# A change to a kernel

A Trainium2 kernel in raw Bass. Each change is traced through the code before it is run; then its result is given, and at the end why.

## The inputs

From the reference program:

~~~python
kernel_name = 'mk_conv_preact_d1_conv_nchw768_r2_e411df'
_drawn_inputs = setup_inputs
def setup_inputs(seed: int=0):
    np.random.seed(seed)
    _w = jnp.asarray
    def _rec_inputs():
        import jax
        import jax.numpy as jnp
        _gk = jax.random.key(seed)
        x = -0.0002221 + 1 * jax.random.normal(jax.random.fold_in(_gk, 1), (32, 384, 32, 32), jnp.float32)
        return x
    x = _rec_inputs()
    def _L0_conv_setup():
        import jax, jax.numpy as jnp
        import numpy as np
        DIM = 384
        HEADS = 12
        B, C, H, W = (32, DIM, 32, 32)
        key = jax.random.key(seed)
        k1, k2, k3, k4 = jax.random.split(key, 4)
        x = jax.random.normal(k1, (B, C, H, W), dtype=jnp.float32)
        scale = 1.0 / np.sqrt(DIM)
        qkv_w = jax.random.normal(k2, (DIM, DIM), dtype=jnp.float32) * scale
        temp = jnp.ones((HEADS, 1), dtype=jnp.float32)
        out_w = jax.random.normal(k3, (DIM, DIM), dtype=jnp.float32) * scale
        out_b = jax.random.normal(k4, (DIM,), dtype=jnp.float32) * 0.01
        return {'x': x, 'qkv_w': qkv_w, 'temp': temp, 'out_w': out_w, 'out_b': out_b}
    _L0_conv_all = _L0_conv_setup()
    _L0_conv_in = {k: v for k, v in _L0_conv_all.items() if k in ('qkv_w', 'temp', 'out_w', 'out_b')}
    del _L0_conv_all
    return {'x': x, 'L0_conv_qkv_w': _L0_conv_in['qkv_w'], 'L0_conv_temp': _L0_conv_in['temp'], 'L0_conv_out_w': _L0_conv_in['out_w'], 'L0_conv_out_b': _L0_conv_in['out_b']}
def setup_inputs(seed=0):
    import zlib
    import numpy as np
    out = dict(_drawn_inputs(seed))
    spreads = {'L0_conv_temp': (1.0, 0.6)}
    factors = {'L0_conv_out_b': 6.263}
    for name, (base, spread) in spreads.items():
        noise = np.random.default_rng([zlib.crc32(name.encode()), seed]).standard_normal(out[name].shape)
        drawn = base * np.exp(spread * noise) if base else spread * noise
        out[name] = jnp.asarray(drawn.astype(out[name].dtype))
    for name, factor in factors.items():
        out[name] = (out[name] * factor).astype(out[name].dtype)
    return out
~~~

## The kernel

This version passes the check below. Parts that the changes do not touch are left out, as marked.

~~~python
from contextlib import ExitStack
import concourse.bass as bass
from concourse import mybir
ALU = mybir.AluOpType
ACT = mybir.ActivationFunctionType
F32 = mybir.dt.float32
F32R = mybir.dt.float32r
AX_X = mybir.AxisListType.X
P = 128
GROUPS = 32
GN_EPS = 1e-5
NORM_FLOOR = 1e-12
SUM_FLOOR = 1e-8
SLOTS = 4
BANK = 512
QUAD = 32
(GN_MEASURED, GN_AGGREGATED, GN_LOGGED, GN_SEEDED, GN_SCALED, GN_RESIDUE, GN_ROOTED, GN_STEPS) = range(1, 9)
# ... lines 18 to 24 stand in the diff
TILE_STEPS = 5
class Image:
    def __init__(self, number, slot):
        self.number, self.slot = number, slot % SLOTS
    def __add__(self, n):
        return Image(self.number + n, self.slot + n)
    def __sub__(self, n):
        return self + -n
    def follows(self, n):
        return not isinstance(self.number, int) or self.number >= n
    def counts(self, each, more=0):
        return self.number * each + more
    def of(self, dram):
        known = isinstance(self.number, int)
        return dram[self.number] if known else dram[bass.ds(self.number, 1)].squeeze(0)
FIRST = Image(0, 0)
def conv_attention(nc, x, qkv_w, temp, out_w, out_b, y):
    B, C, H, W = x.shape
    N = H * W
    HEADS = temp.shape[0]
    D = C // HEADS
    T = C // P
    HPT = P // D
    HALVES = N // BANK
# ... lines 49 to 52 left out
    x_img = x.rearrange("b (p t) h w -> b p (t h w)", t=T)
    y_img = y.rearrange("b (p t) h w -> b p (t h w)", t=T)
    with ExitStack() as ctx:
        def sb(name, shape, dt=F32):
            return ctx.enter_context(nc.sbuf_tensor(name, shape, dt))
        def pb(name, shape):
            return ctx.enter_context(nc.psum_tensor(name, shape, F32))
        def sem(name):
            return ctx.enter_context(nc.semaphore(name))
        X = sb("X", [P, SLOTS, T * N])
        XN = sb("XN", [P, T, N])
        XH = sb("XH", [P, T, N], F32R)
        XL = sb("XL", [P, T, N], F32R)
        WV = sb("WV", [P, 2, T, N])
        WS = sb("WS", [P, 2, T, N])
        UH = sb("UH", [P, T, N], F32R)
        UL = sb("UL", [P, T, N], F32R)
        W1H = sb("W1H", [P, T, C], F32R)
        W1L = sb("W1L", [P, T, C], F32R)
# ... lines 72 to 75 left out
        ones = sb("ones", [P, P])
# ... lines 77 to 79 left out
        bias = sb("bias", [P, T])
        stats = sb("stats", [P, T * HALVES, 6])
# ... lines 82 to 96 left out
        inv = sb("inv", [P, 2, T])
        headsum = sb("headsum", [P, T, QUAD])
        smax = sb("smax", [P, BLOCKS])
# ... lines 100 to 105 stand in the diff
        pick = sb("pick", [P, T, HEADS])
        pi_tot = sb("pi_tot", [P, T])
        dots = sb("dots", [P, 4, T])
        stats_dram = nc.dram_tensor("stats_rows", [P, T * HALVES * 6], F32).ap()
        pi_dram = nc.dram_tensor("pi", [HEADS, BLOCKS * QUADS * (QUAD + 1)], F32).ap()
        acc = pb("acc", [P, T, N])
        spread_ps = pb("spread_ps", [P, 2, BANK])
        scores = spread_ps[:, 1]
        ST = scores[:, N // QUADS:2 * N // QUADS].rearrange("p (b h) -> p b h", h=QUAD)
        EX = scores[:, 0:BLOCKS * HEADS].rearrange("p (b h) -> p b h", h=HEADS)
# ... lines 116 to 123 stand in the diff
        w2_loaded = sem("w2_loaded")
        consts_loaded = sem("consts_loaded")
# ... lines 126 to 133 left out
        weights_hi = sem("weights_hi")
        weights_lo = sem("weights_lo")
        w2_copied = sem("w2_copied")
        w2_lo = sem("w2_lo")
        mm_gn = sem("mm_gn")
        xh_read = sem("xh_read")
        gn_step = sem("gn_step")
# ... lines 141 to 143 left out
        xh_done = sem("xh_done")
        xl_done = sem("xl_done")
        m1_done = sem("m1_done")
# ... lines 147 to 151 left out
        exp_done = sem("exp_done")
        pi_written = [sem(f"pi_written_{t}") for t in range(T)]
# ... lines 154 to 163 stand in the diff
        y_done = sem("y_done")
# ... lines 165 to 171 stand in the diff
        minus_w2 = WV[:, 1].rearrange("p t n -> p (t n)")[:, 0:T * C].rearrange("p (t c) -> p t c", t=T)
        mixed_w2 = WS[:, 1].rearrange("p t n -> p (t n)")[:, 0:T * C]
        def has(j):
            return not isinstance(j.number, int) or 0 <= j.number < B
# ... lines 176 to 184 stand in the diff
            return (T * TILE_STEPS if j.follows(1) else 0) + TILE_STEPS * t + steps
        def scale_of(t):
            return dots[:, 3, t:t + 1]
        def wait_weighed(eng, j, t):
            if by_tiles(j):
                eng.wait_ge(tile_step, tile_steps(j, t, TILE_STEPS))
            else:
                eng.wait_ge(u_step, j.counts(U_STEPS, ATTENDED + t + 1))
        def in_blocks(tile):
            return tile.rearrange("p (b n) -> p b n", n=QUAD)
        def norm_of(j):
            return norm[:, j.slot % 2, 0:1], norm[:, j.slot % 2, 1:2]
        def w_tile(j, t):
# ... lines 198 to 203 stand in the diff
            return X[:, j.slot, t * N:(t + 1) * N]
        def write_stats(eng, j):
            if has(j):
                eng.wait_ge(gn_step, j.counts(GN_STEPS, GN_MEASURED))
                if j.follows(BY_MATMUL + 1):
                    eng.wait_ge(stats_gathered, j.counts(16, -16 * BY_MATMUL))
                eng.dma_start(stats_dram, stats[:].rearrange("p k s -> p (k s)")).then_inc(stats_written, 16)
        def gather_stats(eng, j):
            if has(j):
                eng.wait_ge(gn_step, j.counts(GN_STEPS, GN_AGGREGATED - GN_STEPS))
                eng.wait_ge(stats_written, j.counts(16, 16 - 16 * BY_MATMUL))
# ... lines 215 to 217 left out
        def pipeline(eng, step, first, last):
            loop_first, loop_end = 2, B - 2
            assert (loop_end - loop_first) % SLOTS == 0
            for i in range(first, loop_first):
                step(Image(i, i))
            with eng.Fori(loop_first, loop_end - SLOTS + 1, SLOTS) as i:
                for k in range(SLOTS):
                    step(Image(i + k, loop_first + k))
            for i in range(loop_end, last + 1):
                step(Image(i, i))
        block = ctx.enter_context(nc.Block())
        @block.sync
        def _(sp):
            def load(j):
                if has(j):
# ... lines 233 to 241 stand in the diff
                load(Image(j, j))
            def store(j):
                if has(j):
                    sp.wait_ge(y_done, j.counts(T, T))
                    sp.dma_start(j.of(y_img), X[:, j.slot, :]).then_inc(y_stored, 16)
            def store_part(j, begin, end, finished):
                sp.wait_ge(y_done, j.counts(T, finished))
                columns = slice(begin, end)
                sp.dma_start(j.of(y_img)[:, columns], X[:, j.slot, columns]).then_inc(y_stored, 16)
            def spread_pi(j):
                if has(j):
                    sp.wait_ge(sm_step, j.counts(SM_STEPS, SM_STEPS))
                    tiles = range(1 if by_pe(j) else 0, T)
                    for t in tiles:
                        rows = pi_dram[t * HPT:(t + 1) * HPT].rearrange("h (b q n) -> q (h b) n", b=BLOCKS, q=QUADS)
                        sp.dma_start(rows, PIT[:, t, :]).then_inc(pi_written[t], 16)
                    for t in tiles:
                        sp.wait_ge(pi_written[t], rows_moved(j, t, 16))
                        heads = pi_dram[t * HPT:(t + 1) * HPT].unsqueeze(0)\
                            .to_broadcast([D, HPT, BLOCKS * QUADS * (QUAD + 1)])
                        sp.dma_start(PIB[:, t].rearrange("p b n -> p (b n)"), heads).then_inc(pi_spread[t], 16)
            def step(i):
                if not i.follows(2):
# ... lines 265 to 267 left out
                if has(i - 2) and has(i + 2):
                    sp.wait_ge(y_stored, (i - 2).counts(16, 16))
                    load(i + 2)
                spread_pi(i)
            step(FIRST)
# ... lines 273 to 285 stand in the diff
            pool.memset(head_mask[:], 0.0).then_inc(masks_step, 1)
            pool.wait_ge(masks_step, 2)
# ... lines 288 to 290 left out
            pool.tensor_copy(mixed_w2.rearrange("p (m d h) -> p m d h", d=D, h=HPT),
                             raw_w2.rearrange("p (m h d) -> p m d h", d=D, h=HPT)).then_inc(w2_mixed, 1)
            def x_lo(j, t):
                if has(j) and j.follows(1):
                    pool.wait_ge(xn_done, j.counts(T, t + 1))
                    pool.wait_ge(xh_done, j.counts(T, t + 1))
                    pool.wait_ge(m1_done, j.counts(T))
                    pool.tensor_tensor(XL[:, t, :], XN[:, t, :], XH[:, t, :].bitcast(F32),
                                       ALU.subtract).then_inc(xl_done, 1)
            def step(i):
# ... lines 301 to 303 left out
            pool.wait_ge(xh_done, T)
            pool.wait_ge(xl_done, T - 1)
            pool.tensor_tensor(XL[:, T - 1, :], XN[:, T - 1, :], XH[:, T - 1, :].bitcast(F32),
                               ALU.subtract).then_inc(xl_done, 1)
            for k in range(T):
                pool.wait_ge(w2_copied, k + 1)
                pool.tensor_tensor(W2L[:, k, :], minus_w2[:, k, :], W2H[:, k, :].bitcast(F32),
# ... lines 311 to 318 stand in the diff
        @block.scalar
        def _(act):
            act.dma_start(temp_row[:], temp.rearrange("h a -> a h")).then_inc(consts_loaded, 16)
            act.dma_start(bias[:], out_b.rearrange("(p t) -> p t", t=T)).then_inc(consts_loaded, 16)
            def group_seeds(j):
                if has(j):
                    act.wait_ge(gn_step, j.counts(GN_STEPS, GN_AGGREGATED))
                    act.activation(log_var[:], group_mv[:, 1:2], ACT.Ln, bias=gn_eps[:]).then_inc(gn_step, 1)
                    act.wait_ge(gn_step, j.counts(GN_STEPS, GN_LOGGED))
                    act.activation(seed[:], log_var[:], ACT.Exp, scale=-0.5).then_inc(gn_step, 1)
# ... lines 329 to 340 left out
            def u_hi(j, t):
                if has(j):
                    wait_weighed(act, j, t)
                    if j.follows(1):
                        act.wait_ge(m2_done, j.counts(T))
                        act.wait_ge(ul_done[t], j.counts(1))
                    act.activation(UH[:, t, :], w_tile(j, t), ACT.Copy).then_inc(uh_done, 1)
# ... lines 348 to 357 left out
            def keep_w(i, t):
                if has(i):
                    act.wait_ge(m1_done, i.counts(T, t + 1))
                    if not i.follows(2) and i.follows(1):
                        act.wait_ge(w2_lo, T)
                    if i.follows(2):
                        act.wait_ge(uh_done, i.counts(T, t + 1 - 2 * T))
                        act.wait_ge(ul_done[t], i.counts(1, -1))
                    act.activation(w_tile(i, t), acc[:, t, :], ACT.Copy).then_inc(w_kept, 1)
            def normalise(j, t):
                if has(j):
# ... lines 369 to 371 left out
                    act.activation(XN[:, t, :], x_tile(j, t), ACT.Identity, bias=shift_j,
                                   scale=rstd_j).then_inc(xn_done, 1)
            def x_hi(j, t):
                if has(j):
                    rstd_j, shift_j = norm_of(j)
                    act.wait_ge(gn_step, j.counts(GN_STEPS, GN_STEPS))
                    if j.follows(1):
                        act.wait_ge(m1_done, j.counts(T))
                        act.wait_ge(xl_done, j.counts(T, t + 1 - T))
                    act.activation(XH[:, t, :], x_tile(j, t), ACT.Identity, bias=shift_j,
                                   scale=rstd_j).then_inc(xh_done, 1)
# ... lines 383 to 386 left out
            def widen_heads(j):
                act.wait_ge(heads_kept, pe_spread(j))
                if j.follows(1):
                    act.wait_ge(u_step, (j - 1).counts(U_STEPS, 1))
                act.activation(wide_heads(j).rearrange("p (b d h) -> p b d h", b=BLOCKS, d=D),
                               pi_heads[:].unsqueeze(2).to_broadcast([P, BLOCKS, D, HPT]), ACT.Copy)\
                    .then_inc(heads_widened, 1)
            def step(i):
# ... lines 395 to 418 left out
            def first_steps():
                zero, one, two = FIRST, FIRST + 1, FIRST + 2
# ... lines 421 to 425 left out
                keep_w(zero, 1)
                keep_w(zero, 2)
                act.wait_ge(xn_done, one.counts(T, T - 1))
                normalise(one, T - 1)
                exponentials(zero)
                widen_heads(zero)
                totals(zero)
                u_hi(zero, 0)
                act.wait_ge(w_kept, one.counts(T, 1))
# ... lines 435 to 463 stand in the diff
                columns1 = raw_w1.rearrange("p o (c k) -> p k o c", k=T)
                columns2 = mixed_w2.rearrange("p (m o c) -> p o m c", m=T, o=T)
                for k in ks:
                    for m in range(T):
                        raw = columns1[:, k, m, :] if k < T else columns2[:, k - T, m, :]
                        if k < T:
                            into = turned(k)[:, m * P:(m + 1) * P].rearrange("p (d h) -> p h d", h=HPT)
                        else:
                            into = turned(k)[:, m * P:(m + 1) * P]
                        last = pe.transpose(into, raw, identity[:])
                    last.then_inc(weights_turned, 1)
            def idle_turns(into, count):
                for _ in range(count):
                    pe.matmul(into, ones[:], ones[:], start=True, stop=True)
            def group_means(j):
                pe.wait_ge(groups_set, 2)
                pe.wait_ge(mm_gn, j.counts(MM_VARIANCES, MM_AGGREGATED))
                pe.matmul(small[:, 0:1], group_mean[:], part_mv[:, 0:1], start=True, stop=True).then_inc(mm_gn, 1)
            def group_variances(j):
                pe.wait_ge(mm_gn, j.counts(MM_VARIANCES, MM_SPREAD))
                pe.matmul(small[:, 1:2], group_mean[:], spread[:], start=True, stop=True).then_inc(mm_gn, 1)
            def term(out, m, left, right, n, k):
                w, r = left[n == 1], right[n == 2]
                for h in range(HALVES):
                    last = pe.matmul(out[:, h * BANK:(h + 1) * BANK], w[:, k, m * P:(m + 1) * P],
# ... lines 489 to 491 left out
            def product(out, m, left, right, before, inside):
                order = [(n, k) for k in range(T) for n in (0, 1)] + [(2, k) for k in range(T)]
                for n, k in order:
# ... lines 495 to 497 left out
                    last = term(out, m, left, right, n, k)
# ... lines 499 to 510 left out
            def second_product(j, t, inside):
                def before(n, k):
                    if t == 0 and n == 0:
                        pe.wait_ge(uh_done, j.counts(T, k + 1))
                    if t == 0 and n == 2:
                        pe.wait_ge(ul_done[k], j.counts(1, 1))
                pe.wait_ge(squared, (j + 1).counts(T, t + 1))
                pe.wait_ge(w_kept, (j + 1).counts(T, t + 1))
                product(acc[:, t, :], t, (W2H, W2L), (UH, UL), before, inside).then_inc(m2_done, 1)
            def opening_product(i, order, between):
                for t, ns in order:
                    if ns == (0, 1) and i.follows(1):
                        pe.wait_ge(squared, i.counts(T, t + 1 - T))
                        pe.wait_ge(w_kept, i.counts(T, t + 1 - T))
                    for k in range(T):
                        if not i.follows(1) and (t, ns, k) == (0, (0, 1), 0):
                            pe.wait_ge(first_half, 1)
                            for h in range(HALVES):
# ... lines 529 to 539 stand in the diff
                            last = term(acc[:, t, :], t, (W1H, W1L), (XH, XL), n, k)
                        if t == T - 1 and ns == (0, 1):
                            last.then_inc(xh_read, 1)
                        elif ns == (2,) and k == T - 1:
                            last.then_inc(m1_done, 1)
                        for other in between.get((t, ns, k), ()):
                            other()
            def product_by_k(j):
# ... lines 548 to 560 stand in the diff
                for t, k in lower if j.follows(1) else sorted(lower, key=lambda tk: tk[1]):
                    if t == 0:
                        pe.wait_ge(ul_done[k], j.counts(1, 1))
                    last = term(acc[:, t, :], t, (W2H, W2L), (UH, UL), 2, k)
                    if k == T - 1:
                        last.then_inc(m2_done, 1)
            def head_sums(i):
                if not has(i):
# ... lines 569 to 571 left out
                if i.follows(1):
                    pe.wait_ge(sm_step, i.counts(SM_STEPS))
                for t in range(T):
                    for q in range(QUADS):
                        block_q = square_tile(i, t).rearrange("p (b q r) -> p q b r", q=QUADS, r=QUAD)[:, q]
# ... lines 577 to 582 stand in the diff
                for b in range(BLOCKS):
                    last = pe.transpose(spread_ps[:].rearrange("p k n -> p (k n)")[:, b * P:(b + 1) * P],
                                        wide_heads(j)[:, b * P:(b + 1) * P], identity[:])
# ... lines 586 to 599 stand in the diff
            pe.matmul(temp_ps, ones[0:1, :], temp_row[0:1, :], start=True, stop=True).then_inc(temp_spread, 1)
            idle_turns(acc[:, T - 1, 0:P], IDLE_TURNS[0])
            group_means(FIRST)
# ... lines 603 to 605 left out
            group_variances(FIRST)
            turn_weights(range(1, T))
            idle_turns(acc[:, T - 1, 0:P], IDLE_TURNS[1])
            def turn_w2():
                pe.wait_ge(w2_mixed, 1)
                pe.wait_ge(temp_kept, 1)
# ... lines 612 to 618 stand in the diff
                             (2, hi, 0): [lambda: group_means(FIRST + 1)],
                             (2, hi, 1): [lambda: group_variances(FIRST + 1)]})
            opening_product(FIRST + 1, [(0, hi), (1, hi), (2, hi), (0, lo), (1, lo), (2, lo)],
# ... lines 622 to 629 stand in the diff
        @block.vector
        def _(dve):
            def at_channels(out, per_head):
                return dve.tensor_tensor(out, head_mask[:, :, 0:HEADS],
                                         per_head.unsqueeze(1).to_broadcast([P, T, HEADS]), ALU.mult)
            dve.memset(ones[:], 1.0).then_inc(ones_set, 1)
            dve.memset(gn_eps[:], GN_EPS).then_inc(ones_set, 1)
            def weights_lower(ks):
                for k in ks:
                    dve.wait_ge(weights_hi, k + 1)
                    dve.scalar_tensor_tensor(W1L[:, k, :], turned(k), 1.0, W1H[:, k, :].bitcast(F32), ALU.mult,
                                             ALU.subtract).then_inc(weights_lo, 1)
            def chain(semaphore, base):
                done = [0]
                def link(instruction, follows=True):
                    done[0] += 1
                    instruction.then_inc(semaphore, 1)
# ... lines 647 to 666 stand in the diff
            def part_spreads(j):
                dve.wait_ge(mm_gn, j.counts(MM_VARIANCES, MM_MEANS))
                dve.tensor_scalar(offset[:], small[:, 0:1], part_mv[:, 0:1], None, ALU.subtract).then_inc(mm_gn, 1)
                dve.wait_ge(mm_gn, j.counts(MM_VARIANCES, MM_OFFSET))
                dve.tensor_scalar(spread[:], offset[:], offset[:], part_mv[:, 1:2], ALU.mult, ALU.add)\
                    .then_inc(mm_gn, 1)
            def moments_kept(j):
                dve.wait_ge(mm_gn, j.counts(MM_VARIANCES, MM_VARIANCES))
                dve.tensor_copy(group_mv[:], small[:, 0:2]).then_inc(gn_step, 1)
            def group_moments(j):
                if has(j):
                    dve.wait_ge(stats_gathered, j.counts(16, 16 - 16 * BY_MATMUL))
                    dve.memset(wait_cell[:], 0.0)
                    dve.bn_aggr(group_mv[:], gathered[:]).then_inc(gn_step, 1)
# ... lines 681 to 700 left out
            def keep_w(i, t):
                dve.wait_ge(m1_done, i.counts(T, t + 1))
                dve.wait_ge(w2_lo, T)
                dve.tensor_copy(w_tile(i, t), acc[:, t, :]).then_inc(w_kept, 1)
            def x_hi(j, t):
                rstd_j, shift_j = norm_of(j)
                dve.wait_ge(gn_step, j.counts(GN_STEPS, GN_STEPS))
                dve.wait_ge(xh_read, j.counts(T, t + 1 - T))
                dve.wait_ge(xl_done, j.counts(T, t + 1 - T))
                dve.tensor_scalar(XH[:, t, :], x_tile(j, t), rstd_j, shift_j, ALU.mult, ALU.add).then_inc(xh_done, 1)
# ... lines 711 to 728 left out
            def softmax_shift(j):
# ... lines 730 to 735 left out
                link(dve.tensor_tensor(SE[:], ST[:, :, 0:HEADS],
                                       smax[:].unsqueeze(2).to_broadcast([P, BLOCKS, HEADS]), ALU.subtract),
                     follows=False)
            def softmax_divide(j):
                if not has(j):
# ... lines 741 to 743 left out
                link(dve.tensor_reduce(ssum[:], EX, AX_X, ALU.add))
                link(dve.reciprocal(srec[:], ssum[:]))
# ... lines 746 to 751 stand in the diff
                    for t in range(T):
                        if j.follows(2) or rows_moved(j, t) > 0:
                            dve.wait_ge(pi_written[t], rows_moved(j, t))
                link(dve.transpose(PIT[:, :, 0:QUAD], scores[:, P:P + HEADS * BLOCKS]))
                link(dve.tensor_reduce(PIT[:, :, QUAD], PIT[:, :, 0:QUAD], AX_X, ALU.add), follows=False)
            def dot(j, t):
                if has(j):
# ... lines 759 to 761 left out
                    dve.tensor_tensor_reduce(in_blocks(square_tile(j, t)), PIB[:, t, :, 0:QUAD],
                                             in_blocks(square_tile(j, t)), 1.0, 0.0,
                                             ALU.mult, ALU.add, dots[:, 0, t:t + 1]).then_inc(u_step, 1)
            def attention(j, k):
                total, dot_all, both, inverse = pi_tot[:], dots[:, 0], dots[:, 1], dots[:, 2]
# ... lines 767 to 778 left out
                done.then_inc(u_step, 1)
            def weigh(j, t):
                if has(j):
                    dve.wait_ge(u_step, j.counts(U_STEPS, ATTENDED))
                    dve.wait_ge(w_kept, j.counts(T, t + 1))
                    dve.scalar_tensor_tensor(in_blocks(w_tile(j, t)), in_blocks(w_tile(j, t)), dots[:, 3, t:t + 1],
                                             PIB[:, t, :, 0:QUAD], ALU.mult, ALU.mult).then_inc(u_step, 1)
            def attend_tile(j, t, within=()):
                total, dot_t, both, inverse = pi_tot[:, t:t + 1], dots[:, 0, t:t + 1], dots[:, 1, t:t + 1], dots[:, 2, t:t + 1]
                base = tile_steps(j, t, 0)
                if t == 0 and by_pe(j):
# ... lines 790 to 798 stand in the diff
                    dot(j, t)
                    dve.tensor_reduce(total, PIB[:, t, :, QUAD], AX_X, ALU.add).then_inc(tile_step, 1)
                for other in within:
                    other()
                dve.wait_ge(tile_step, base + 1)
                dve.wait_ge(u_step, j.counts(U_STEPS, t + 1))
                dve.scalar_tensor_tensor(both, total, SUM_FLOOR, dot_t, ALU.add, ALU.add).then_inc(tile_step, 1)
                dve.wait_ge(tile_step, base + 2)
                dve.reciprocal(inverse, both).then_inc(tile_step, 1)
                dve.wait_ge(tile_step, base + 3)
                dve.scalar_tensor_tensor(scale_of(t), total, SUM_FLOOR, inverse, ALU.add, ALU.mult).then_inc(tile_step, 1)
                dve.wait_ge(tile_step, base + 4)
# ... lines 811 to 827 stand in the diff
                    finish_half(j, 2, h)
            def u_lo(j, t):
                if has(j):
                    dve.wait_ge(uh_done, j.counts(T, t + 1))
                    wait_weighed(dve, j, t)
                    if j.follows(1):
                        dve.wait_ge(m2_done, j.counts(T))
                    dve.tensor_tensor(UL[:, t, :], w_tile(j, t), UH[:, t, :].bitcast(F32),
                                      ALU.subtract).then_inc(ul_done[t], 1)
            def finish(j, t):
                if not has(j):
                    return
                dve.wait_ge(m2_done, j.counts(T, t + 1))
                dve.scalar_tensor_tensor(x_tile(j, t), acc[:, t, :], bias[:, t:t + 1], x_tile(j, t),
                                         ALU.add, ALU.add).then_inc(y_done, 1)
            def step(i):
# ... lines 844 to 860 left out
                group_stats(i + 2, [0])
                softmax_shift(i)
# ... lines 863 to 868 stand in the diff
                              AX_X, ALU.add).then_inc(groups_set, 1)
            dve.wait_ge(groups_set, 1)
            dve.tensor_scalar(group_mean[:].rearrange("p (g k) -> p g k", k=PER_GROUP),
                              spans[:].unsqueeze(2).to_broadcast([P, P // PER_GROUP, PER_GROUP]),
                              1.0 / PER_GROUP, None, ALU.mult).then_inc(groups_set, 1)
            group_stats(FIRST, range(T))
            part_moments(FIRST)
            def head_columns(t):
                dve.tensor_reduce(head_mask[:, t, t * HPT:(t + 1) * HPT],
                                  identity[:].rearrange("p (d h) -> p h d", h=HPT), AX_X, ALU.add).then_inc(heads_set, 1)
# ... lines 879 to 884 left out
            dve.wait_ge(temp_spread, 1)
            at_channels(pick[:], temp_ps).then_inc(temp_kept, 1)
# ... lines 887 to 893 stand in the diff
                x_lo(FIRST, t)
            one, two, three = FIRST + 1, FIRST + 2, FIRST + BY_MATMUL
# ... lines 896 to 922 stand in the diff
            dve.memset(wait_cell[:], 0.0).then_inc(u_step, U_STEPS - T)
            softmax_shift(one)
            group_norm(two)
            softmax_divide(one)
            for t in range(T):
# ... lines 928 to 934 stand in the diff
    import numpy as _np
    import concourse.bacc as _bacc
# ... lines 937 to 949 left out
~~~

## The check

Each version is built for the chip and then run in the instruction-level simulator with its race detector on. The run must end, and the outputs must be finite and agree with the reference within bounds. A version can fail by a data race, a semaphore race, a deadlock, NaN or inf, wrong values, a read of memory that it has not written, or a refusal by the build. The simulator fills memory that was never written with NaN and refuses most reads of bytes that still belong to an earlier tile. The race detector takes semaphore waits and drains, with what follows from them, as order. Queue order serves between TensorE's matmuls and transposes, except in the row-tile case below; on another engine it does not order a compute instruction's write after an earlier compute instruction's read, whatever the distance. It also counts as data races, when nothing orders them, two engines on one PSUM bank and 32-partition quadrant, reads included; two matmuls from different row tiles of one tiling mode into one bank and quadrant; and two Pool instructions in which different Q7 cores both read or both write the same 16 partitions, the cores being counted from each operand's start partition. A wait on an engine's compute instruction covers its earlier compute instructions. Most reads of SBUF or PSUM bytes last written under another tensor's name are refused, padding included.

## Change 1, to the kernel above

~~~diff
--- before.py
+++ after.py
@@ -18,7 +18,7 @@
 MM_AGGREGATED, MM_MEANS, MM_OFFSET, MM_SPREAD, MM_VARIANCES = range(1, 6)
 BY_MATMUL = 3
 HEADSUM_STEPS = 3
-IDLE_TURNS = (4, 4, 15)
+IDLE_TURNS = (4, 4)
 SM_SHIFTED, SM_STEPS = 3, 8
 ATTENDED = 3 + 4
 U_STEPS = ATTENDED + 3
@@ -100,6 +100,7 @@
         SE = sb("SE", [P, BLOCKS, HEADS])
         ssum = sb("ssum", [P, BLOCKS])
         srec = sb("srec", [P, BLOCKS])
+        pi_part = sb("pi_part", [P, HPT])
         pi_heads = sb("pi_heads", [P, BLOCKS, HPT])
         PIT = sb("PIT", [P, T, QUAD + 1])
         PIB = sb("PIB", [P, T, BLOCKS * QUADS, QUAD + 1])
@@ -116,8 +117,9 @@
         PI = scores[:, P:P + HEADS * BLOCKS].rearrange("p (h b) -> p h b", h=HEADS)
         small = spread_ps[:, 0]
         temp_ps = scores[:, C:C + HEADS]
-        first_loaded = [sem(f"first_loaded_{k}") for k in range(T * HALVES)]
+        first_loaded = [sem(f"first_loaded_{t}") for t in range(T)]
         first_half = sem("first_half")
+        second_hi = sem("second_hi")
         x_loaded = sem("x_loaded")
         y_stored = sem("y_stored")
         w1_loaded = sem("w1_loaded")
@@ -154,10 +156,12 @@
         pi_spread = [sem(f"pi_spread_{t}") for t in range(T)]
         u_step = sem("u_step")
         tile_step = sem("tile_step")
+        tile_held = sem("tile_held")
         heads_kept = sem("heads_kept")
         heads_widened = sem("heads_widened")
         rows_spread = sem("rows_spread")
         totals_kept = sem("totals_kept")
+        totals_spread = sem("totals_spread")
         uh_done = sem("uh_done")
         ul_done = [sem(f"ul_done_{t}") for t in range(T)]
         m2_done = sem("m2_done")
@@ -165,7 +169,7 @@
         def turned(k):
             if k in (T, T + 1):
                 return (scores, small)[k - T][:, 0:C]
-            bank = k if k < T else T * HALVES - 1
+            bank = (T * HALVES - 1, T, T - 1, T * HALVES - 1)[k if k < T else T]
             return acc[:, bank // HALVES, (bank % HALVES) * BANK:(bank % HALVES) * BANK + C]
         raw_w1 = WV[:, 0].rearrange("p t n -> p (t n)")[:, 0:T * C].rearrange("p (t c) -> p t c", t=T)
         raw_w2 = WS[:, 0].rearrange("p t n -> p (t n)")[:, 0:T * C]
@@ -176,9 +180,9 @@
         def by_tiles(j):
             return not j.follows(1) or has(j) and not has(j + 1)
         def by_pe(j):
-            return not j.follows(1)
+            return by_tiles(j)
         def pe_spread(j):
-            return 1
+            return 2 if j.follows(1) else 1
         def rows_moved(j, t, more=0):
             return j.counts(16, more - (16 if t == 0 and True else 0))
         def tile_steps(j, t, steps):
@@ -198,6 +202,8 @@
             return WV[:, j.slot % 2, t, :]
         def square_tile(j, t):
             return WS[:, j.slot % 2, t, :]
+        def wide_part(j):
+            return square_tile(j + 1, 1)[:, 0:P]
         def wide_heads(j):
             return square_tile(j + 1, 0)
         def x_tile(j, t):
@@ -233,9 +239,8 @@
                     if j.follows(2):
                         sp.wait_ge(x_loaded, j.counts(16, -16))
                     sp.dma_start(X[:, j.slot, :], j.of(x_img)).then_inc(x_loaded, 16)
-            for k in range(T * HALVES):
-                columns = slice(k * BANK, (k + 1) * BANK)
-                sp.dma_start(X[:, FIRST.slot, columns], FIRST.of(x_img)[:, columns]).then_inc(first_loaded[k], 16)
+            for t in range(T):
+                sp.dma_start(x_tile(FIRST, t), FIRST.of(x_img)[:, t * N:(t + 1) * N]).then_inc(first_loaded[t], 16)
             sp.dma_start(raw_w1, qkv_w.rearrange("(t p) c -> p t c", t=T)).then_inc(w1_loaded, 16)
             sp.dma_start(raw_w2, out_w.rearrange("(p t) o -> p (t o)", t=T)).then_inc(w2_loaded, 16)
             for j in range(1, SLOTS):
@@ -273,13 +278,16 @@
             step(FIRST + 1)
             write_stats(sp, FIRST + BY_MATMUL)
             gather_stats(sp, FIRST + BY_MATMUL)
-            pipeline(sp, step, 2, B)
+            pipeline(sp, step, 2, B - 1)
+            held = Image(B - 2, B - 2)
+            store_part(held, 0, (T - 1) * N, T - 1)
+            store_part(held, (T - 1) * N, T * N, T)
             last = Image(B - 1, B - 1)
             for t in range(T - 1):
                 store_part(last, t * N, (t + 1) * N, t + 1)
             for h in range(HALVES):
                 store_part(last, (T - 1) * N + h * BANK, (T - 1) * N + (h + 1) * BANK, T + h)
-            sp.wait_ge(y_stored, (B - 1 + T - 1 + HALVES) * 16)
+            sp.wait_ge(y_stored, (B - 2 + 2 + T - 1 + HALVES) * 16)
         @block.gpsimd
         def _(pool):
             pool.memset(identity[:], 0.0).then_inc(masks_step, 1)
@@ -311,8 +319,8 @@
                                    ALU.subtract).then_inc(w2_lo, 1)
             step(FIRST)
             pool.wait_ge(tile_step, tile_steps(FIRST, T - 1, TILE_STEPS))
+            pool.wait_ge(ul_done[T - 1], 1)
             x_lo(FIRST + 2, 0)
-            pool.wait_ge(ul_done[T - 1], 1)
             x_lo(FIRST + 2, 1)
             x_lo(FIRST + 2, 2)
             pipeline(pool, step, 2, B)
@@ -435,29 +443,43 @@
                 square_w(one, 0)
                 act.wait_ge(w_kept, one.counts(T, 2))
                 square_w(one, 1)
-                group_seeds(two)
                 square_w(one, 2)
                 keep_w(one, 2)
+                group_seeds(two)
                 u_hi(zero, 1)
                 u_hi(zero, 2)
                 exponentials(one)
                 for t in range(T):
                     normalise(two, t)
                     x_hi(two, t)
-            def x_hi_half():
+            def x_hi_first():
                 rstd_0, shift_0 = norm_of(FIRST)
                 act.wait_ge(gn_step, GN_STEPS)
                 act.activation(XH[:, 0, 0:BANK], x_tile(FIRST, 0)[:, 0:BANK], ACT.Identity, bias=shift_0,
                                scale=rstd_0).then_inc(first_half, 1)
                 act.activation(XH[:, 0, BANK:N], x_tile(FIRST, 0)[:, BANK:N], ACT.Identity, bias=shift_0,
                                scale=rstd_0).then_inc(xh_done, 1)
+                act.wait_ge(second_hi, 1)
+                act.activation(XH[:, 2, :], x_tile(FIRST, 2), ACT.Identity, bias=shift_0,
+                               scale=rstd_0).then_inc(xh_done, T - 1)
             w1_higher()
-            x_hi_half()
-            for t in range(1, T):
-                x_hi(FIRST, t)
+            x_hi_first()
             w2_higher()
             first_steps()
-            pipeline(act, step, 2, B)
+            pipeline(act, step, 2, B - 1)
+            last = Image(B - 1, B - 1)
+            widen_heads(last)
+            act.wait_ge(heads_kept, pe_spread(last) + 1)
+            act.wait_ge(u_step, last.counts(U_STEPS, 2 - U_STEPS))
+            act.activation(wide_part(last).rearrange("p (d h) -> p d h", d=D),
+                           pi_part[:].unsqueeze(1).to_broadcast([P, D, HPT]), ACT.Copy).then_inc(heads_widened, 1)
+            u_hi(last, 0)
+            act.wait_ge(m2_done, last.counts(T))
+            act.wait_ge(xl_done, last.counts(T, T))
+            act.wait_ge(m1_done, last.counts(T, T))
+            act.activation(XN[:, 0, :], acc[:, T - 1, :], ACT.Identity, bias=bias[:, T - 1:T]).then_inc(tile_held, 1)
+            u_hi(last, 1)
+            u_hi(last, 2)
         @block.tensor
         def _(pe):
             def turn_weights(ks):
@@ -529,11 +551,17 @@
                                 if h == 1:
                                     pe.wait_ge(xh_done, 1)
                                 for w in (W1H, W1L):
+                                    if w is W1L:
+                                        pe.wait_ge(weights_lo, 1)
                                     pe.matmul(acc[:, 0, h * BANK:(h + 1) * BANK], w[:, 0, 0:P],
                                               XH[:, 0, h * BANK:(h + 1) * BANK], start=(w is W1H), stop=False)
                             continue
+                        if not i.follows(1) and (t, ns) == (0, (0, 1)):
+                            pe.wait_ge(weights_lo, k + 1)
+                            if k == 1:
+                                pe.wait_ge(second_hi, 1)
                         for n in ns:
-                            if t == 0 and n == 0:
+                            if t == 0 and n == 0 and (i.follows(1) or k == T - 1):
                                 pe.wait_ge(xh_done, i.counts(T, k + 1))
                             if t == 0 and n == 2:
                                 pe.wait_ge(xl_done, i.counts(T, k + 1))
@@ -548,13 +576,17 @@
                 for k in range(T):
                     pe.wait_ge(uh_done, j.counts(T, k + 1))
                     for t in range(T):
-                        if k == 0 and j.follows(1):
+                        if k == 0 and j.follows(1) and t == T - 1:
+                            pe.wait_ge(tile_held, 1)
+                        elif k == 0 and j.follows(1):
                             acc_left(j - 1, t)
                         elif k == 0:
                             pe.wait_ge(squared, (j + 1).counts(T, t + 1))
                             pe.wait_ge(w_kept, (j + 1).counts(T, t + 1))
                         for n in (0, 1):
                             term(acc[:, t, :], t, (W2H, W2L), (UH, UL), n, k)
+                        if k == 0 and t == 0 and not j.follows(1):
+                            group_variances(j + 2)
                     if k == 0 and not j.follows(1):
                         head_sums(j + 1)
                 lower = [(t, k) for t in range(T) for k in range(T)]
@@ -577,6 +609,10 @@
                         last = pe.matmul(scores[q * QUAD:(q + 1) * QUAD, 0:N // QUADS], headsum[:, t, :],
                                          block_q, start=(t == 0), stop=(t == T - 1))
                 last.then_inc(scores_done, 1)
+            def spread_totals(j):
+                pe.wait_ge(heads_widened, pe_spread(j) + 1)
+                pe.wait_ge(y_done, (j - 1).counts(T, 1))
+                pe.matmul(acc[:, 0, 0:1], wide_part(j), ones[:, 0:1], start=True, stop=True).then_inc(totals_spread, 1)
             def spread_heads(j):
                 pe.wait_ge(heads_widened, pe_spread(j))
                 pe.wait_ge(sm_step, j.counts(SM_STEPS, SM_STEPS))
@@ -586,14 +622,14 @@
                 last.then_inc(rows_spread, 1)
             def step(i):
                 if not has(i):
-                    idle_turns(small[:, P:2 * P], IDLE_TURNS[2])
                     product_by_k(i - 1)
                     return
+                late = not has(i + 1)
                 first_product(i, 0)
                 first_product(i, 1)
                 first_product(i, 2)
                 second_product(i - 1, 0, {(2, 0): lambda: head_sums(i)})
-                second_product(i - 1, 1, {})
+                second_product(i - 1, 1, {(1, 2): lambda: spread_heads(i), (2, 1): lambda: spread_totals(i)} if late else {})
                 second_product(i - 1, 2, {})
             pe.wait_ge(consts_loaded, 32)
             pe.wait_ge(ones_set, 1)
@@ -612,7 +648,6 @@
                 pe.wait_ge(gn_step, GN_AGGREGATED)
                 turn_weights(range(T, 2 * T))
             hi, lo = (0, 1), (2,)
-            pe.wait_ge(weights_lo, T)
             opening_product(FIRST, [(0, hi), (1, hi), (0, lo), (2, hi), (1, lo), (2, lo)],
                             {(0, hi, 2): [turn_w2],
                              (0, lo, 2): [lambda: pe.wait_ge(w2_copied, T)],
@@ -622,8 +657,7 @@
                             {(0, hi, 1): [lambda: head_sums(FIRST)],
                              (1, hi, 2): [lambda: spread_heads(FIRST)],
                              (1, lo, 0): [lambda: pe.wait_ge(tile_step, tile_steps(FIRST, 0, TILE_STEPS)),
-                                          lambda: group_means(FIRST + 2)],
-                             (2, lo, 1): [lambda: group_variances(FIRST + 2)]})
+                                          lambda: group_means(FIRST + 2)]})
             pe.wait_ge(w2_lo, T)
             product_by_k(FIRST)
             pipeline(pe, step, 2, B)
@@ -647,20 +681,21 @@
                     if follows:
                         dve.wait_ge(semaphore, base + done[0])
                 return link
-            def group_stats(j, tiles):
+            def half_stats(j, ks):
                 if not has(j):
                     return
                 if j.follows(1):
                     dve.wait_ge(x_loaded, j.counts(16))
-                if j.follows(BY_MATMUL + 1) and tiles[0] == 0:
+                if j.follows(BY_MATMUL + 1) and ks[0] == 0:
                     dve.wait_ge(stats_written, j.counts(16, -16 * BY_MATMUL))
-                for t in tiles:
-                    for h in range(HALVES):
-                        if not j.follows(1):
-                            dve.wait_ge(first_loaded[t * HALVES + h], 16)
-                        last = dve.bn_stats(stats[:, t * HALVES + h, :], x_tile(j, t)[:, h * BANK:(h + 1) * BANK])
-                    if t == T - 1:
+                for k in ks:
+                    if not j.follows(1):
+                        dve.wait_ge(first_loaded[k // HALVES], 16)
+                    last = dve.bn_stats(stats[:, k, :], X[:, j.slot, k * BANK:(k + 1) * BANK])
+                    if k == T * HALVES - 1:
                         last.then_inc(gn_step, 1)
+            def group_stats(j, tiles):
+                half_stats(j, [t * HALVES + h for t in tiles for h in range(HALVES)])
             def part_moments(j):
                 dve.wait_ge(gn_step, j.counts(GN_STEPS, GN_MEASURED))
                 dve.bn_aggr(part_mv[:], stats[:].rearrange("p k s -> p (k s)")).then_inc(mm_gn, 1)
@@ -746,6 +781,10 @@
                 if by_pe(j):
                     dve.tensor_tensor(pi_heads[:], EX[:, :, 0:HPT],
                                       srec[:].unsqueeze(2).to_broadcast([P, BLOCKS, HPT]), ALU.mult).then_inc(heads_kept, 1)
+                    if j.follows(1):
+                        dve.wait_ge(heads_kept, pe_spread(j))
+                        dve.tensor_reduce(pi_part[:], pi_heads[:].rearrange("p b h -> p h b"), AX_X, ALU.add)\
+                            .then_inc(heads_kept, 1)
                 link(dve.tensor_tensor(PI.rearrange("p h b -> p b h"), EX,
                                        srec[:].unsqueeze(2).to_broadcast([P, BLOCKS, HEADS]), ALU.mult))
                 if j.follows(1):
@@ -790,9 +829,13 @@
                     rows = spread_ps[:].rearrange("p k (b n) -> p (k b) n", n=QUAD)
                     dve.wait_ge(rows_spread, pe_spread(j))
                     dve.wait_ge(squared, j.counts(T, t + 1))
-                    dve.wait_ge(totals_kept, 1)
+                    if not j.follows(1):
+                        dve.wait_ge(totals_kept, 1)
                     dve.tensor_tensor_reduce(in_blocks(square_tile(j, t)), rows, in_blocks(square_tile(j, t)), 1.0, 0.0,
                                              ALU.mult, ALU.add, dot_t).then_inc(u_step, 1)
+                    if j.follows(1):
+                        total = acc[:, 0, 0:1]
+                        dve.wait_ge(totals_spread, 1)
                     dve.memset(wait_cell[:], 0.0).then_inc(tile_step, 1)
                 else:
                     rows = PIB[:, t, :, 0:QUAD]
@@ -811,17 +854,20 @@
                 dve.wait_ge(w_kept, j.counts(T, t + 1))
                 dve.scalar_tensor_tensor(in_blocks(w_tile(j, t)), in_blocks(w_tile(j, t)), scale_of(t), rows,
                                          ALU.mult, ALU.mult).then_inc(tile_step, 1)
+            def finish_held(j):
+                dve.wait_ge(tile_held, 1)
+                dve.tensor_tensor(x_tile(j, T - 1), XN[:, 0, :], x_tile(j, T - 1), ALU.add).then_inc(y_done, 1)
             def finish_half(j, t, h):
                 columns = slice(h * BANK, (h + 1) * BANK)
                 dve.wait_ge(m2_done, j.counts(T, t + 1))
                 dve.scalar_tensor_tensor(x_tile(j, t)[:, columns], acc[:, t, columns], bias[:, t:t + 1],
                                          x_tile(j, t)[:, columns], ALU.add, ALU.add).then_inc(y_done, 1)
             def last_step(j):
-                finish(j - 1, 2)
-                for t in range(T):
+                for t in range(1, T):
                     attend_tile(j, t)
                 for t in range(T):
                     u_lo(j, t)
+                finish_held(j - 1)
                 finish(j, 0)
                 finish(j, 1)
                 for h in range(HALVES):
@@ -863,6 +909,8 @@
                 softmax_divide(i)
                 group_stats(i + 2, range(1, T))
                 finish(i - 1, 0)
+                if not has(i + 1):
+                    attend_tile(i, 0)
                 finish(i - 1, 1)
             dve.wait_ge(masks_step, 3)
             dve.tensor_reduce(spans[:], identity[:].rearrange("p (g k) -> p g k", k=PER_GROUP),
@@ -887,7 +935,11 @@
             dve.wait_ge(temp_kept, 1)
             dve.tensor_reduce(temp_o[:], pick[:], AX_X, ALU.add).then_inc(temp_kept, 1)
             group_norm(FIRST)
-            weights_lower(range(T))
+            weights_lower([0])
+            dve.wait_ge(gn_step, GN_STEPS)
+            dve.tensor_scalar(XH[:, 1, :], x_tile(FIRST, 1), norm_of(FIRST)[0], norm_of(FIRST)[1], ALU.mult, ALU.add)\
+                .then_inc(second_hi, 1)
+            weights_lower(range(1, T))
             for t in range(T):
                 normalise(FIRST, t)
             for t in range(T - 1):
@@ -896,27 +948,30 @@
             group_stats(one, range(T))
             part_moments(one)
             dve.wait_ge(mm_gn, one.counts(MM_VARIANCES, MM_AGGREGATED))
-            group_stats(two, [0])
+            half_stats(two, [0, 1])
             part_spreads(one)
             dve.wait_ge(temp_kept, 2)
             dve.tensor_tensor(head_temp[:], head_mask[:], temp_o[:].unsqueeze(2).to_broadcast([P, T, QUAD]),
                               ALU.mult).then_inc(temp_kept, 1)
             moments_kept(one)
+            half_stats(two, [2])
             group_norm(one)
             for t in range(T):
                 x_hi(one, t)
+            half_stats(two, [3])
             head_sum_weights(FIRST)
             normalise(one, 0)
             normalise(one, 1)
             softmax_shift(FIRST)
             softmax_divide(FIRST)
-            group_stats(two, [1, 2])
+            half_stats(two, [4, 5])
             part_moments(two)
+            dve.wait_ge(mm_gn, two.counts(MM_VARIANCES, MM_AGGREGATED))
+            half_stats(three, [0, 1])
             attend_tile(FIRST, 0)
             keep_w(one, 0)
-            dve.wait_ge(mm_gn, two.counts(MM_VARIANCES, MM_AGGREGATED))
+            keep_w(one, 1)
             part_spreads(two)
-            keep_w(one, 1)
             attend_tile(FIRST, 1, [lambda: moments_kept(two)])
             head_sum_weights(one)
             attend_tile(FIRST, 2)
@@ -928,7 +983,7 @@
                 u_lo(FIRST, t)
             finish(FIRST, 0)
             finish(FIRST, 1)
-            group_stats(three, range(T))
+            half_stats(three, range(2, T * HALVES))
             pipeline(dve, step, 2, B)
 _INS = ["x", "L0_conv_qkv_w", "L0_conv_temp", "L0_conv_out_w", "L0_conv_out_b"]
 def kernel(**inputs):
~~~

### Trace

1. Hunks in order.
- `IDLE_TURNS` loses its third entry; the idle turns into `small` in the last PE step go.
- New SBUF `pi_part` [P, 4]. `first_loaded` shrinks from 6 to 3 semaphores; `second_hi`, `tile_held`, `totals_spread` are added (no net change).
- `turned(k)`: k=0,1,2,5 go to acc banks 5,3,2,5.
- `by_pe` now covers image 31 too; `pe_spread` is 2 there. `wide_part` = square_tile(j+1,1)[:, 0:128].
- SP: three loads of image 0; pipeline to B-1; held image 30 stored in two parts.
- Pool: the `ul_done` wait is moved earlier.
- ACT: `group_seeds(two)` moved, `x_hi_first`, explicit tail for image 31.
- PE: finer `weights_lo` waits, `group_variances(two)` moved, `spread_totals`, `tile_held` wait.
- DVE: `half_stats`, `pi_part` reduce, `attend_tile(31, 0)` in step 31, `finish_held`, new opening order.

2. Sizes: T=3, N=1024, HPT=4, D=32, BLOCKS=8; acc is banks 0-5, small and scores are banks 6 and 7. The new SBUF is 16 bytes of data.

3. Loads: `first_loaded[k // HALVES]` for k=0..5 gives 0,0,1,1,2,2, and each DMA covers columns t*1024..(t+1)*1024. Each half read lies inside its loaded tile.

4. Can the opening product overwrite turned weights that are still read? t=0 writes banks 0 and 1, which hold none. W1H is safe because `first_half` follows `w1_higher` on ACT. W1L[0] waits `weights_lo` 1, k=1 waits 2, k=2 waits 3. Tile 1 (banks 2, 3) starts after `(0, hi, 2)`, hence after `weights_lo` 3, the last reads of turned(1) and turned(2). turned(5) reuses bank 5 in `turn_w2`, also after 3. The idle turns use bank 4.

5. XH of image 0: tile 0 by ACT (`first_half`, then xh_done 1), tile 1 by DVE (`second_hi`), tile 2 by ACT after `act.wait_ge(second_hi, 1)` with increment 2, making 3. PE at k=0 waits `first_half` and xh_done 1, at k=1 `second_hi`, at k=2 xh_done 3. Pool's wait of 3 covers XH[:, 2]. The DVE form of x_lo for image 0 is left out; if it waits t+1, its wait of 2 is met only at 3, which follows `second_hi`. `second_hi` itself needs gn_step 8, with no dependence on PE's first product.

6. Statistics: does an early `half_stats(two, [0, 1])` overwrite stats that are still read? DVE has just waited mm_gn for image one's AGGREGATED, so bn_aggr finished. `half_stats(three, [0, 1])` comes after waiting mm_gn 11, image two's bn_aggr. gn_step is incremented only at k=5, at the old positions. Image 3 needs x_loaded 48, which the first SLOTS loads supply.

7. Moved `group_variances(two)`: it waits mm_gn 14, from `part_spreads(two)`, which follows `keep_w(one, 1)` (m1_done 5, after (1, lo)). group_means(two) ran in (1, lo, 0) after tile_step 5, so spread rows in `small` are finished with. PE then needs uh_done 1, squared 4, w_kept 4; ACT gives these before `group_seeds(two)`, now placed after `keep_w(one, 2)`. DVE sits in `moments_kept(two)` at mm_gn 15, and PE reaches it after k=0, t=0. Would the old position of group_seeds matter? With it moved, PE's t=1 and t=2 waits on squares and kept tiles do not depend on the moments. No cycle.

8. Pool's earlier `ul_done[2]` wait depends on DVE `u_lo(FIRST, 2)`, which needs ACT's u_hi and tile steps of image 0. Nothing there awaits XL of image 2.

9. Image 31, heads: heads_kept 1 from image 0, 2 after pi_heads, 3 after pi_part, with a wait of 2 before the reduce. ACT waits 2, then 3. widen_heads(31) writes WS[:, 0, 0] after u_step 301, dot(30, 0). wide_part is WS[:, 0, 1, 0:128]; its wait is 310+2-10=302, dot(30, 1). Both old uses are over. heads_widened goes 1, 2, 3, matching PE's waits of 2 and 3.

10. spread_heads(31) writes banks 6 and 7 inside second_product(30, 1) after sm_step 256, so all scores reads are done. The accumulating group is in banks 2 and 3. spread_totals writes bank 0 after y_done 91, i.e. after finish(30, 0). Its value is sum over positions of pi_part per (d h) channel, the same total that the row route produces. Operands are fp32, the output one column.

11. Deadlock at that place? DVE step 31: softmax_divide, finish(30, 0), attend_tile(31, 0), finish(30, 1). finish(30, 0) needs m2_done 91, from second_product(30, 0), which precedes. attend_tile(31, 0) needs rows_spread 2 and totals_spread 1, both from inside second_product(30, 1); that product waits only on heads_widened and y_done 91. finish(30, 1) follows it. ACT's step body is left out; the printed u_hi for image 30 needs m2_done 90 and image 30's weighing, which precede, so no printed line closes a cycle.

12. DVE reads `total = acc[:, 0, 0:1]` in two instructions, one PSUM input each, legal. What keeps PE out of bank 0 meanwhile? acc_left(30, 0) alone would perhaps be met at 91, before these reads. But product_by_k(31) first waits uh_done 94, from u_hi(31, 0), which waits tile_step 20, the weighing that follows both reads. That also protects the spread rows. dots columns are rewritten after u_step and tile_step self-waits.

13. Rows: FIRST and 31 skip pi_written[0]. softmax_divide(31) waits 31*16-16=480 for t=0, exactly images 1..30. Tiles 1 and 2 wait 512 on the spread.

14. Held tile: ACT waits m2_done 93, xl_done 96, m1_done 96, then writes XN[:, 0] from banks 4 and 5. xl_done 96 ends Pool's reads of XN. PE's t=2, k=0 waits tile_held, so banks 4 and 5 are not touched during the read. t=1 waits through acc_left, whose body is left out. finish_held adds x and raises y_done to 93; acc+bias+x matches finish. ACT's bias operand is a [P, 1] column.
DVE's u_lo(31, 2) precedes finish_held and needs uh_done 96; ACT reaches that after tile_held, with no wait on finish_held.

15. Stores: SP's step store line is left out; the earlier end at B with only image 31 explicit fits store(i-2). Then 30 whole images, 2 held parts, 4 last parts: 36*16, the final wait. y_done thresholds 92, 93, 94, 95, 96, 97 follow DVE's order. x_tile(30) is not reloaded.

16. Weighing: no printed line fails. The riskiest new access is the total in bank 0, closed by u_hi(31, 0)'s tile_step wait ahead of uh_done 94. What remains is the unprinted step bodies. The forecast is a pass.

Verdict before the run: it passes the check (chance of passing: 84 in 100).

### Result

The version passed the check. It also gave the right result on a Trainium2 chip.

## Why change 1 passed

A near version failed with a data race:

~~~text
PsumBankConflict: PSUM bank conflict (core 0): PE WRITE(acc) and the earlier DVE READ(acc) both use PSUM bank 0, partitions 0-31, and nothing orders them: the earlier instruction is DVE instruction #24 and engine PE is only synchronized with DVE instructions through #23.
[cut]
~~~

From that version to this one:

~~~diff
--- before.py
+++ after.py
@@ -170,5 +170,5 @@
             if k in (T, T + 1):
                 return (scores, small)[k - T][:, 0:C]
-            bank = k if k < T else T * HALVES - 1
+            bank = (T * HALVES - 1, T, T - 1, T * HALVES - 1)[k if k < T else T]
             return acc[:, bank // HALVES, (bank % HALVES) * BANK:(bank % HALVES) * BANK + C]
         raw_w1 = WV[:, 0].rearrange("p t n -> p (t n)")[:, 0:T * C].rearrange("p (t c) -> p t c", t=T)
~~~

The easiest place to break is the start of image 0's opening product. The change removes `pe.wait_ge(weights_lo, T)` before it. The first matmul, into `acc[:, 0, h * BANK:(h + 1) * BANK]` with `W1H`, now follows only `first_half`, which orders ACT's reads of the turned weights but not DVE's `weights_lower`.

In the near version `bank = k if k < T else T * HALVES - 1` put `turned(0)` in bank 0 and `turned(1)` in bank 1, the two banks that output tile 0 writes. The message says that a PE write and a DVE read of `acc` share bank 0, with PE synchronized only through DVE #23 and the read at #24. It names no source lines; the read is likely `weights_lower([0])`.

The passing tuple sends k = 0, 1, 2 to banks 5, 3, 2, and k = 5 to bank 5. Tile 0 then touches no turned weights. Before tile 1 writes banks 2 and 3, or `turn_w2` reuses bank 5, PE has passed `pe.wait_ge(weights_lo, k + 1)` at k = 2, so all three DVE reads are over. The old kernel's banks were safe under the removed wait.

The rule is the check's, one PSUM bank and quadrant shared by two engines without order; the Trainium skill's PSUM page describes the same collision as a hardware error.

The trace in hindsight. The forecast was right. Step 4 decided it: "t=0 writes banks 0 and 1, which hold none", with `weights_lo` 3 passed before banks 2, 3 and 5 are reused. The last step named a different access, the total in bank 0, as riskiest; the near run points to the turned weights.

Two statements in it were false, without harm to the forecast. Step 7 says of `uh_done` 1, `squared` 4 and `w_kept` 4 that "ACT gives these", but `w_kept` 4 comes from DVE's `keep_w(one, 0)`, and ACT itself waits for it before `square_w(one, 0)`; DVE gives it before `part_spreads(two)`, so the conclusion stands. Step 11 says that the product "waits only on heads_widened and y_done 91", but `second_product(30, 1)` also waits for `squared` 95 and `w_kept` 95, and `spread_heads` waits for `sm_step` 256, which DVE's `softmax_divide(31)` gives before `finish(30, 0)`.

Step 5 assumed the unprinted form of DVE's `x_lo` for image 0; steps 11, 14 and 15 leaned on unprinted ACT step, `acc_left` and SP store lines. The passing run settles those doubts for the simulator, and the chip run adds a right result there.

To carry over. When one wait ahead of a matmul sequence is split into later, finer waits, list each PSUM bank that the matmuls before each finer wait write, and check that no other engine still reads data staged there.
